# A change to a kernel

A Trainium2 kernel in Tile for eight cores. Each change is traced through the code before it is run; then its result is given, and at the end why.

## The inputs

From the reference program:

~~~python
kernel_name = 'mk_xattn_ffn_d2_seqx_r4_fcbc5c'
~~~

The reference program's inputs, by name, type and shape, before any split over the cores:

~~~text
x: bfloat16 [4, 512, 256]
ctx_1024: bfloat16 [4, 1601, 256]
L0_xattn_gamma_media: bfloat16 [256]
L0_xattn_beta_media: bfloat16 [256]
L0_xattn_gamma_lat: bfloat16 [256]
L0_xattn_beta_lat: bfloat16 [256]
L0_xattn_Wq: bfloat16 [256, 1024]
L0_xattn_bq: bfloat16 [1024]
L0_xattn_Wkv: bfloat16 [256, 2048]
L0_xattn_bkv: bfloat16 [2048]
L0_xattn_Wo: bfloat16 [1024, 256]
L0_xattn_bo: bfloat16 [256]
L0_ffn_w_router: bfloat16 [256, 8]
L0_ffn_w1: bfloat16 [8, 256, 1024]
L0_ffn_w2: bfloat16 [8, 1024, 256]
L0_ffn_bias: bfloat16 [1, 1, 256]
L1_xattn_Wq: bfloat16 [256, 256]
L1_xattn_Wk: bfloat16 [256, 256]
L1_xattn_Wv: bfloat16 [256, 256]
L1_ffn_W1: bfloat16 [8, 256, 1024]
L1_ffn_b1: bfloat16 [8, 1024]
L1_ffn_W2: bfloat16 [8, 1024, 256]
L1_ffn_b2: bfloat16 [8, 256]
L1_ffn_Wr: bfloat16 [256, 8]
L1_ffn_br: bfloat16 [8]
~~~

## The kernel

This version passes the check below.

~~~python
import ml_dtypes
import numpy as np
import concourse.bass as bass
from concourse import mybir
from concourse.libnrt import PhysicalAddress, logical_to_physical_core_id
from concourse.kernels.custom_comms.operand import DstId, remote_transfer
F32 = mybir.dt.float32
BF = mybir.dt.bfloat16
AF = mybir.ActivationFunctionType
ALU = mybir.AluOpType
AX = mybir.AxisListType
PSUM = bass.MemoryType.PSUM
I32 = mybir.dt.int32
POOL = mybir.EngineType.Pool
DVE = mybir.EngineType.DVE
CHIP = [list(range(8))]
EPS = 1e-5
CH0 = [(128 * c, 128) for c in range(16)] + [(2048, 65)]
CT = [(128 * t, 128) for t in range(12)] + [(1536, 65)]
def input_shard_spec():
    b = ("core_a", "core_b")
    return {
        "x": (b, None, None),
        "ctx_1024": (b, None, None),
        "L0_xattn_Wq": (None, "hbm"),
        "L0_xattn_bq": ("hbm",),
        "L0_xattn_Wo": ("hbm", None),
    }
def pair_exchange(tc, recv, send, name):
    with tc.collective(replica_groups=CHIP, shared_outs=[recv], sems=1, alternate_barrier_sems=True) as cc:
        for arm in tc.SwitchCoreId([POOL], n=128):
            lg = arm.logical
            peer = logical_to_physical_core_id(lg ^ 1, arm.node_id_4, trn_type="TRN2")
            pa = PhysicalAddress.from_phys(peer)
            cc.remote_dma_fused([
                remote_transfer(
                    dst_ids=[DstId(rid=pa.rid, pnc=pa.pnc)],
                    dma_engine_mask=0xFFFF,
                    remote_sem=cc.sems[0].sem,
                    src=send,
                    dst=recv,
                )
            ])
        cc.wait_inc(cc.sems[0], 16, acquire=[recv], expected_ns=1200)
def allgather(tc, every, mine, ns=1000):
    with tc.collective(replica_groups=CHIP, shared_outs=[every], sems=1) as cc:
        (recv,) = cc.sems
        inc = cc.remote_dma_broadcast_einops(every, mine, remote_sem=recv, repeat="R p f -> S p R f")
        cc.wait_inc(recv, inc, acquire=[every], expected_ns=ns)
def network(tc, ins, out, consts, pid, flag, safe):
    nc = tc.nc
    half = pid % 2
    V, S, T, G = nc.vector, nc.scalar, nc.tensor, nc.gpsimd
    with (
        tc.tile_pool(name="const", bufs=1) as cp,
        tc.tile_pool(name="w", bufs=1) as wp,
        tc.tile_pool(name="we", bufs=1) as wep,
        tc.tile_pool(name="act", bufs=1) as ap_,
        tc.tile_pool(name="tmp", bufs=3) as tp,
        tc.tile_pool(name="psS", bufs=2, space=PSUM) as psS,
        tc.tile_pool(name="psO", bufs=1, space=PSUM) as psO,
        tc.tile_pool(name="moe", bufs=2) as mp,
        tc.tile_pool(name="psM", bufs=2, space=PSUM) as psM,
    ):
        ctx = cp.tile([128, 13, 256], BF, name="ctx")
        c2d = ins["ctx_1024"][0]
        xt = cp.tile([128, 4, 256], BF, name="xt")
        x2d = ins["x"][0]
        nc.sync.dma_start(out=xt[:, 0:2, :], in_=x2d[bass.ds(half * 256, 256), :].rearrange("(t p) d -> p t d", p=128))
        nc.sync.dma_start(out=xt[:, 2:4, :], in_=x2d[bass.ds(256 - half * 256, 256), :].rearrange("(t p) d -> p t d", p=128))
        def load_ctx(eng, g):
            eng.dma_start(out=ctx[:, 4 * g:4 * g + 4, :], in_=c2d[512 * g:512 * g + 512, :].rearrange("(t p) d -> p t d", p=128))
        load_ctx(nc.scalar, 0)
        ident = cp.tile([128, 128], BF, name="ident")
        nc.sync.dma_start(out=ident[:], in_=consts["ident"][:, :])
        def columns(vecs, name):
            vb = cp.tile([8, 128], BF, name=name + "r")
            res, r0 = [], 0
            for eng, key, n, lo in vecs:
                v = ins["L0_xattn_" + key]
                v = v[:] if lo is None else v[bass.ds(lo, 128 * n)]
                eng.dma_start(out=vb[r0:r0 + n, :], in_=v.rearrange("(c p) -> c p", p=128))
                r0 += n
            vps = psM.tile([128, 512], BF, name="tps", tag="mm")
            T.transpose(vps[:, 0:8], vb[:], ident[:8, :8])
            vf = cp.tile([128, 8], F32, name=name)
            S.copy(vf[:], vps[:, 0:8])
            r0 = 0
            for eng, key, n, lo in vecs:
                res.append(vf[:, r0:r0 + n])
                r0 += n
            return res
        gm, bm, gl, bl = columns([(nc.scalar, k, 2, None) for k in ("gamma_media", "beta_media", "gamma_lat", "beta_lat")], "lnv")
        bq, bk = columns([(nc.gpsimd, "bq", 4, None), (nc.gpsimd, "bkv", 4, half * 512)], "bqk")
        wq = wp.tile([128, 2, 512], BF, name="wq")
        nc.sync.dma_start(out=wq[:], in_=ins["L0_xattn_Wq"].rearrange("(c p) n -> p c n", p=128))
        wk = wp.tile([128, 2, 512], BF, name="wk")
        wkv = ins["L0_xattn_Wkv"].rearrange("(c p) n -> p c n", p=128)
        nc.sync.dma_start(out=wk[:], in_=wkv[:, :, bass.ds(half * 512, 512)])
        load_ctx(nc.sync, 1)
        wv = wp.tile([128, 2, 512], BF, name="wv")
        nc.sync.dma_start(out=wv[:], in_=wkv[:, :, bass.ds(half * 512 + 1024, 512)])
        load_ctx(nc.sync, 2)
        nc.sync.dma_start(out=ctx[0:65, 12, :], in_=c2d[1536:1601, :])
        bv = cp.tile([128, 512], BF, name="bv")
        nc.gpsimd.dma_start(out=bv[:], in_=ins["L0_xattn_bkv"][bass.ds(half * 512 + 1024, 512)].partition_broadcast(128))
        def rowvec(name, v, n):
            t = cp.tile([128, n], BF, name=name)
            nc.sync.dma_start(out=t[:], in_=v.partition_broadcast(128))
            return t
        wraw = {}
        for k in ("Wk", "Wv", "Wq"):
            t = wp.tile([128, 2, 256], BF, name="raw" + k)
            nc.sync.dma_start(out=t[:], in_=ins["L1_xattn_" + k].rearrange("(c p) n -> p c n", p=128))
            wraw[k] = t
        wo = wp.tile([128, 4, 256], BF, name="wo")
        nc.sync.dma_start(out=wo[:], in_=ins["L0_xattn_Wo"].rearrange("(h p) n -> p h n", p=128))
        wr0 = wp.tile([128, 2, 8], BF, name="wr0")
        nc.sync.dma_start(out=wr0[:], in_=ins["L0_ffn_w_router"].rearrange("(c p) e -> p c e", p=128))
        wr1 = wp.tile([128, 2, 8], BF, name="wr1")
        nc.sync.dma_start(out=wr1[:], in_=ins["L1_ffn_Wr"].rearrange("(c p) e -> p c e", p=128))
        tri = cp.tile([128, 128], BF, name="tri")
        nc.sync.dma_start(out=tri[:], in_=consts["tri"][:, :])
        onesb = cp.tile([128, 128], BF, name="onesb")
        G.memset(onesb[:], 1.0)
        b1b = cp.tile([64, 128], BF, name="b1b")
        nc.sync.dma_start(out=b1b[:], in_=ins["L1_ffn_b1"].rearrange("e (c p) -> (e c) p", p=128))
        b2 = cp.tile([8, 256], BF, name="b2")
        nc.sync.dma_start(out=b2[:], in_=ins["L1_ffn_b2"][:, :])
        ones = cp.tile([128, 1], F32, name="ones")
        G.memset(ones[:], 1.0)
        mhalf = cp.tile([128, 16], F32, name="mhalf")
        G.memset(mhalf[:], -0.5)
        wall1 = wep.tile([128, 8, 2, 1024], BF, name="wall1")
        wall2 = wep.tile([128, 8, 8, 256], BF, name="wall2")
        def load_experts(k1, k2):
            for e in range(8):
                nc.sync.dma_start(out=wall1[:, e], in_=ins[k1][e].rearrange("(c p) f -> p c f", p=128))
                nc.sync.dma_start(out=wall2[:, e], in_=ins[k2][e].rearrange("(c p) d -> p c d", p=128))
        load_experts("L0_ffn_w1", "L0_ffn_w2")
        bo = rowvec("bo", ins["L0_xattn_bo"][:], 256)
        fb = rowvec("fb", ins["L0_ffn_bias"][0, 0], 256)
        br = rowvec("br", ins["L1_ffn_br"][:], 8)
        before = cp.tile([128, 8], F32, name="before")
        nc.sync.dma_start(out=before[:], in_=consts["before"][pid, :].partition_broadcast(128))
        iota = cp.tile([128, 256], F32, name="iota")
        nc.sync.dma_start(out=iota[:], in_=consts["iota"][:, :])
        tie = cp.tile([128, 8], F32, name="tie")
        nc.sync.dma_start(out=tie[:], in_=consts["tie"][:, :])
        def mean_var(mv, src, p):
            st = tp.tile([128, 6], F32, name="st", tag="st")
            V.bn_stats(st[:p], src)
            V.bn_aggr(mv, st[:p])
        def mean_vars(items):
            st = tp.tile([128, 4, 6], F32, name="st4", tag="st4")
            for j, (mv, src, p) in enumerate(items):
                V.bn_stats(st[:p, j, :], src)
            for j, (mv, src, p) in enumerate(items):
                V.bn_aggr(mv, st[:p, j, :])
        def rsq(o, v, mul=1.0, add=EPS):
            p, n = o.shape[0], o.shape[1]
            V.tensor_scalar(out=o, in0=v, scalar1=mul, scalar2=add, op0=ALU.mult, op1=ALU.add)
            G.tensor_tensor(out=o, in0=o, in1=mhalf[:p, 0:n], op=ALU.pow)
        def transpose_group(src, tiles, dc):
            ps = psM.tile([128, 512], BF, name="tps", tag="mm")
            w = 0
            for (t, rows) in tiles:
                T.transpose(ps[:, w:w + rows], src[:rows, t, dc * 128:dc * 128 + 128], ident[:rows, :rows])
                w += rows
            return ps, w
        rows = [r for _, r in CT]
        cgroups = [[(4 * g + j, 128) for j in range(4)] for g in range(3)] + [[(12, 65)]]
        kvT = ap_.tile([128, 2, 2113], BF, name="kvT", tag="kvT")
        xh = ap_.tile([128, 4, 256], BF, name="xh", tag="xh")
        chat = ap_.tile([128, 13, 256], BF, name="chat", tag="chat")
        qT = ap_.tile([128, 4, 512], BF, name="qT")
        kT = ap_.tile([128, 4, 2176], BF, name="kT", tag="kT")
        G.memset(kT[:, :, 2113:2176], 0.0)
        vv = ap_.tile([128, 17, 4, 129], BF, name="vv", tag="vv")
        G.memset(vv[:, :, :, 128:129], 1.0)
        startup = tc.manual_schedule(engines={DVE})
        startup.__enter__()
        xmv = tp.tile([128, 4, 2], F32, name="xmv")
        xs = tp.tile([128, 4], F32, name="xs")
        def qproj(h):
            ps = psM.tile([128, 512], F32, name="qps", tag="mm")
            for dc in range(2):
                T.matmul(ps[:], wq[:, dc, 128 * h:128 * h + 128], kvT[:, dc, 0:512], start=dc == 0, stop=dc == 1)
            S.activation(qT[:, h, :], ps[:], AF.Identity, bias=bq[:, h:h + 1])
        def kproj(h, g, eng=None):
            eng = eng or ("v", "s")[(h + g) % 2]
            c0 = 512 * g
            w = min(512, 2113 - c0)
            ps = psM.tile([128, 512], F32, name="kps", tag="mm")
            for dc in range(2):
                T.matmul(ps[:, :w], wk[:, dc, 128 * h:128 * h + 128], kvT[:, dc, c0:c0 + w], start=dc == 0, stop=dc == 1)
            if eng == "v":
                V.tensor_scalar(out=kT[:, h, c0:c0 + w], in0=ps[:, :w], scalar1=bk[:, h:h + 1], scalar2=None, op0=ALU.add)
            else:
                S.activation(kT[:, h, c0:c0 + w], ps[:, :w], AF.Identity, bias=bk[:, h:h + 1])
        def vproj(hp, c):
            o, p = CH0[c]
            ps = psM.tile([128, 512], F32, name="vps", tag="mm")
            for dc in range(2):
                T.matmul(ps[:p, 0:256], kvT[:, dc, o:o + p], wv[:, dc, 256 * hp:256 * hp + 256], start=dc == 0, stop=dc == 1)
            V.tensor_tensor(out=vv[:p, c, 2 * hp:2 * hp + 2, 0:128], in0=ps[:p, 0:256].rearrange("p (h d) -> p h d", h=2),
                            in1=bv[:p, 256 * hp:256 * hp + 256].rearrange("p (h d) -> p h d", h=2), op=ALU.add)
        cmv = tp.tile([128, 13, 2], F32, name="cmv")
        crs = tp.tile([128, 13], F32, name="crs")
        V.memset(cmv[:], 1.0)
        def ctx_stats(g):
            tl = cgroups[g]
            mean_vars([(cmv[:p, t, :], ctx[:p, t, :], p) for (t, p) in tl])
            t0, n = tl[0][0], len(tl)
            rsq(crs[:, t0:t0 + n], cmv[:, t0:t0 + n, 1])
        def ctx_apply(g):
            for (t, p) in cgroups[g]:
                V.tensor_scalar(out=chat[:p, t, :], in0=ctx[:p, t, :], scalar1=cmv[:p, t, 0:1], scalar2=crs[:p, t:t + 1], op0=ALU.subtract, op1=ALU.mult)
            for dc in range(2):
                ps, w = transpose_group(chat, cgroups[g], dc)
                o = 512 + 512 * g
                S.activation(kvT[:, dc, o:o + w], ps[:, :w], AF.Identity, bias=bm[:, dc:dc + 1], scale=gm[:, dc:dc + 1])
        zero = wp.tile([128, 512], BF, name="zero")
        V.memset(zero[:], 0.0)
        warm = psS.tile([128, 2, 512], F32, name="warm", tag="S")
        for _ in range(14):
            T.matmul(warm[:, 0, :], zero[:, 0:128], zero[:], start=True, stop=True)
        ctx_stats(0)
        mean_vars([(xmv[:, t, :], xt[:, t, :], 128) for t in range(4)])
        rsq(xs[:], xmv[:, :, 1], 1.0 + EPS, EPS * EPS)
        ctx_apply(0)
        for t in range(4):
            V.tensor_scalar(out=xh[:, t, :], in0=xt[:, t, :], scalar1=xmv[:, t, 0:1], scalar2=xs[:, t:t + 1], op0=ALU.subtract, op1=ALU.mult)
        for dc in range(2):
            ps, w = transpose_group(xh, [(t, 128) for t in range(4)], dc)
            S.activation(kvT[:, dc, 0:512], ps[:], AF.Identity, bias=bl[:, dc:dc + 1], scale=gl[:, dc:dc + 1])
        qproj(0)
        kproj(0, 0, "s")
        ctx_stats(1)
        startup.__exit__(None, None, None)
        wT = {}
        k1T = ap_.tile([128, 2, 1664], BF, name="k1T")
        G.memset(k1T[:, :, 1601:1664], 0.0)
        v1 = ap_.tile([128, 13, 8, 33], BF, name="v1")
        G.memset(v1[:, :, :, 32:33], 1.0)
        for k in ("Wk", "Wv", "Wq"):
            wT[k] = wp.tile([128, 2, 256], BF, name="T" + k)
        def wtrans(k):
            ps = psM.tile([128, 2, 2, 128], BF, name="wtp", tag="mm")
            for dc in range(2):
                for c in range(2):
                    T.transpose(ps[:, dc, c, :], wraw[k][:, c, 128 * dc:128 * dc + 128], ident[:])
            V.tensor_copy(wT[k][:], ps[:].rearrange("p d c q -> p d (c q)"))
        cxT = ap_.tile([128, 2, 1601], BF, name="cxT", tag="chat")
        def rawT(g):
            ps = psM.tile([128, 2, 512], BF, name="rtp", tag="mm")
            w = 0
            for (t, p) in cgroups[g]:
                for dc in range(2):
                    T.transpose(ps[:, dc, w:w + p], ctx[:p, t, dc * 128:dc * 128 + 128], ident[:p, :p])
                w += p
            S.copy(cxT[:, :, 512 * g:512 * g + w], ps[:, :, :w])
        def k1proj(g):
            c0 = 512 * g
            w = min(512, 1601 - c0)
            ps = psS.tile([128, 2, 512], F32, name="k1p", tag="S")
            for co in range(2):
                for dc in range(2):
                    T.matmul(ps[:, co, :w], wT["Wk"][:, dc, 128 * co:128 * co + 128], cxT[:, dc, c0:c0 + w], start=dc == 0, stop=dc == 1)
            S.copy(k1T[:, :, c0:c0 + w], ps[:, :, :w])
        def v1proj(g):
            ps = psS.tile([128, 4, 256], F32, name="v1p", tag="S")
            for j, (t, p) in enumerate(cgroups[g]):
                o = 128 * t
                for dc in range(2):
                    T.matmul(ps[:p, j, :], cxT[:, dc, o:o + p], wT["Wv"][:, dc, :], start=dc == 0, stop=dc == 1)
            n, p = len(cgroups[g]), cgroups[g][0][1]
            S.copy(v1[:p, 4 * g:4 * g + n, :, 0:32].rearrange("p c h d -> p (c h) d"), ps[:p, 0:n, :].rearrange("p c (h d) -> p (c h) d", h=8))
        b1f = cp.tile([128, 64], F32, name="b1f")
        def b1trans():
            ps = psM.tile([128, 512], BF, name="tps", tag="mm")
            T.transpose(ps[:, 0:64], b1b[:], ident[:64, :64])
            V.tensor_copy(b1f[:], ps[:, 0:64])
        F = {0: [], 1: [], 2: [], 3: []}
        F[0] = [lambda h=h: qproj(h) for h in (1, 2, 3)] + [lambda g=g: kproj(1, g) for g in range(5)]
        a = [lambda c=c: vproj(1, c) for c in range(17)]
        b = [lambda g=g: kproj(2, g) for g in range(5)]
        F[1] = a[:6] + b[0:1] + a[6:9] + b[1:2] + a[9:12] + b[2:3] + a[12:15] + b[3:4] + a[15:] + b[4:]
        prep = [lambda k=k: wtrans(k) for k in ("Wk", "Wv", "Wq")] + [b1trans]
        prep += [lambda g=g: rawT(g) for g in range(4)]
        F[3] = prep
        prep = [lambda g=g: k1proj(g) for g in range(4)] + [lambda g=g: v1proj(g) for g in range(4)]
        F[2] = [lambda g=g: kproj(3, g) for g in range(5)]
        oT = ap_.tile([128, 4, 512], BF, name="oT")
        xb = ap_.tile([128, 2, 256], F32, name="xb")
        for t in range(2):
            G.tensor_tensor(out=xb[:, t, :], in0=xt[:, t, :], in1=bo[:], op=ALU.add)
        lall = ap_.tile([128, 8, 2], F32, name="lall")
        l1all = ap_.tile([128, 2, 8], F32, name="l1all")
        def l0_finish(h, part, ops):
            rl = tp.tile([128, 2, 1], F32, name="rl")
            on = tp.tile([128, 2, 128], BF, name="on")
            o3 = ops[:, 0:258].rearrange("p (q d) -> p q d", q=2)
            V.reciprocal(rl[:], o3[:, :, 128:129])
            V.tensor_tensor(out=on[:], in0=o3[:, :, 0:128], in1=rl[:].broadcast_to([128, 2, 128]), op=ALU.mult)
            ps = psM.tile([128, 512], BF, name="tps", tag="mm")
            for q in range(2):
                T.transpose(ps[:, 128 * q:128 * q + 128], on[:, q, :], ident[:])
            V.tensor_copy(oT[:, h, 256 * part:256 * part + 256], ps[:, 0:256])
            V.tensor_copy(lall[:, 2 * h + part, :], o3[:, :, 128:129].rearrange("p q o -> p (q o)"))
        def safe_attn(q, keys, n, scale, o, vals, first):
            mx = tp.tile([128, 8], F32, name="mx")
            starts = list(range(0, n, 512))
            for i, c0 in enumerate(starts):
                w = min(512, n - c0)
                sp = psS.tile([128, 2, 512], F32, name="ssp", tag="S")
                T.matmul(sp[:, 0, :w], q, keys(c0, w), start=True, stop=True)
                V.tensor_reduce(out=mx[:, i:i + 1], in_=sp[:, 0, :w], axis=AX.X, op=ALU.max)
            nm = tp.tile([128, 1], F32, name="snm")
            V.tensor_reduce(out=nm[:], in_=mx[:, 0:len(starts)], axis=AX.X, op=ALU.max)
            V.tensor_scalar(out=nm[:], in0=nm[:], scalar1=-float(scale), scalar2=None, op0=ALU.mult)
            for c0 in starts:
                w = min(512, n - c0)
                sp = psS.tile([128, 2, 512], F32, name="ssp", tag="S")
                T.matmul(sp[:, 0, :w], q, keys(c0, w), start=True, stop=True)
                pq = tp.tile([128, 2, 512], BF, name="spq", tag="pt")
                S.activation(pq[:, 0, :w], sp[:, 0, :w], AF.Exp, bias=nm[:], scale=float(scale))
                for d in range(0, w, 128):
                    p = min(128, w - d)
                    ps = psM.tile([128, 512], BF, name="tps", tag="mm")
                    T.transpose(ps[:p, 0:128], pq[:, 0, d:d + p], ident[:])
                    V.tensor_copy(pq[:p, 1, 0:128], ps[:p, 0:128])
                    T.matmul(o, pq[:p, 1, 0:128], vals((c0 + d) // 128, p), start=(first and c0 + d == 0), stop=(c0 + d + 128 >= n), skip_group_check=True)
        send = ap_.tile([128, 2, 256], BF, name="send", tag="send")
        recv = ap_.tile([128, 2, 256], BF, name="recv")
        units = [(1, 0), (0, 0), (1, 1), (0, 1), (1, 2), (1, 3), (0, 2), (0, 3)]
        obank = {}
        def bank(u):
            if u not in obank:
                obank[u] = psO.tile([128, 512], F32, name="ops", tag="O%d" % (u % 2))
            return obank[u]
        def av(pt, group):
            for j, (u, c) in enumerate(group):
                h, p = units[u][1], CH0[c][1]
                for q in range(2):
                    T.matmul(bank(u)[:, 129 * q:129 * q + 129], pt[:p, j, 128 * q:128 * q + 128], vv[:p, c, h, :],
                             start=(c == 0 and q == 0), stop=(c == 16), skip_group_check=True)
                if c == 16:
                    unit_end(u)
        def unit_end(u):
            part, h = units[u]
            l0_finish(h, part, bank(u))
            if h < 3:
                return
            if part == 1:
                ps = psM.tile([128, 2, 256], F32, name="ops2", tag="mm")
            for t in range(2):
                if part == 0:
                    ownp.append(psM.tile([128, 2, 256], F32, name="ops2", tag="mm"))
                    ps = ownp[t]
                for k in range(4):
                    T.matmul(ps[:, t, :], oT[:, k, 256 * part + 128 * t:256 * part + 128 * t + 128], wo[:, k, :], start=(k == 0), stop=(k == 3))
            if part == 1:
                V.tensor_copy(send[:], ps[:])
                pair_exchange(tc, recv[:], send[:], "ex0")
        ownp = []
        if safe:
            for g in range(1, 4):
                ctx_stats(g)
                ctx_apply(g)
            for g in range(1, 5):
                kproj(0, g)
            for c in range(17):
                vproj(0, c)
            for h in range(4):
                for f in F[h]:
                    f()
            for u, (part, h) in enumerate(units):
                for q in range(2):
                    c0 = 256 * part + 128 * q
                    safe_attn(qT[:, h, c0:c0 + 128], lambda c0, w: kT[:, h, c0:c0 + w], 2113, 128 ** -0.5,
                              bank(u)[:, 129 * q:129 * q + 129], lambda c, p: vv[:p, c, h, :], q == 0)
                unit_end(u)
        else:
            for h in range(2):
                fill = list(F[h])
                nf = len(fill)
                pend = None
                done = 0
                both = (bank(2 * h + 1), bank(2 * h))
                def av2(pt, c, j):
                    p = CH0[c][1]
                    for qt in (2, 3, 0, 1):
                        T.matmul(both[qt // 2][:, 129 * (qt % 2):129 * (qt % 2) + 129], pt[:p, j, 128 * qt:128 * qt + 128], vv[:p, c, h, :],
                                 start=(c == 0 and qt % 2 == 0), stop=(c == 16), skip_group_check=True)
                for i, c in enumerate(range(0, 17, 2)):
                    if h == 0:
                        g = i // 2
                        if i % 2 == 0 and g < 4:
                            kproj(0, g + 1, "s")
                        elif i % 2 == 1 and g < 3:
                            ctx_apply(g + 1)
                            if g < 2:
                                ctx_stats(g + 2)
                    sp = psS.tile([128, 2, 512], F32, name="sp", tag="S")
                    pt = tp.tile([128, 2, 512], BF, name="pt", tag="pt")
                    nj = min(2, 17 - c)
                    for j in range(nj):
                        o, p = CH0[c + j]
                        T.matmul(sp[:p, j, :], kT[:, h, o:o + p], qT[:, h, :], start=True, stop=True)
                    p = CH0[c][1]
                    S.activation(pt[:p, 0:nj, :], sp[:p, 0:nj, :], AF.Exp, scale=float(128 ** -0.5))
                    if h == 0:
                        for j in range(nj):
                            vproj(0, c + j)
                    if pend is not None:
                        for j in range(2):
                            av2(pend[0], pend[1] + j, j)
                    pend = (pt, c)
                    tgt = nf * (i + 1) // 9
                    while done < tgt:
                        fill[done]()
                        done += 1
                av2(pend[0], 16, 0)
                for u in (2 * h, 2 * h + 1):
                    unit_end(u)
            chunks = [(u, c) for u in range(4, 8) for c in range(17)]
            fills = []
            pend = []
            plan = {4: F[2], 5: [], 6: F[3], 7: []}
            for i in range(0, 68, 4):
                group = chunks[i:i + 4]
                for (u, c) in group:
                    if c == 0:
                        while fills:
                            fills.pop(0)()
                        fills = list(plan[u])
                        per = (len(fills) + 3) // 4
                sp = psS.tile([128, 4, 256], F32, name="sp", tag="S")
                pt = tp.tile([128, 4, 256], BF, name="pt", tag="pt")
                for j, (u, c) in enumerate(group):
                    part, h = units[u]
                    T.matmul(sp[:, j, :], kT[:, h, 128 * c:128 * c + 128], qT[:, h, 256 * part:256 * part + 256], start=True, stop=True)
                S.activation(pt[:], sp[:], AF.Exp, scale=float(128 ** -0.5))
                pend.append((pt, group))
                if len(pend) > 1:
                    av(*pend.pop(0))
                for _ in range(per):
                    if fills:
                        fills.pop(0)()
            for w in pend:
                av(*w)
        for f in prep:
            f()
        for t in range(2):
            V.tensor_tensor(out=xb[:, t, :], in0=xb[:, t, :], in1=recv[:, t, :], op=ALU.add)
        x1 = [ap_.tile([128, 256], F32, name="x1_%d" % t) for t in range(2)]
        def prime(func, src):
            scr = tp.tile([128, 1], F32, name="scr")
            S.activation(scr[:], src, func)
        def keep_warm(rhs, n):
            wt = psS.tile([128, 2, 512], F32, name="warm", tag="S")
            for _ in range(n):
                T.matmul(wt[:, 0, 0:rhs.shape[-1]], zero[:, 0:128], rhs, start=True, stop=True)
        def norm_T(xin, tag, t):
            mv = tp.tile([128, 1, 2], F32, name="mv")
            mean_var(mv[:, 0, :], xin[:], 128)
            r = tp.tile([128, 1], F32, name="rstd")
            rsq(r[:], mv[:, :, 1])
            xn = ap_.tile([128, 256], BF, name="xn_%d" % t)
            V.tensor_scalar(out=xn[:], in0=xin[:], scalar1=mv[:, 0, 0:1], scalar2=r[:], op0=ALU.subtract, op1=ALU.mult)
            hT = ap_.tile([128, 2, 128], BF, name="hT_%d" % t)
            ps = psM.tile([128, 512], BF, name="tps", tag="mm")
            for dc in range(2):
                T.transpose(ps[:, 128 * dc:128 * dc + 128], xn[:, 128 * dc:128 * dc + 128], ident[:])
            V.tensor_copy(hT[:], ps[:, 0:256].rearrange("p (c q) -> p c q", c=2))
            return hT, xn
        def norm_pair(xin, add):
            mv = [tp.tile([128, 1, 2], F32, name="mv") for _ in range(2)]
            r = [tp.tile([128, 1], F32, name="rstd") for _ in range(2)]
            xn = [ap_.tile([128, 256], BF, name="xn_%d" % t) for t in range(2)]
            hT = [ap_.tile([128, 2, 128], BF, name="hT_%d" % t) for t in range(2)]
            with tc.manual_schedule(engines={DVE}):
                for t in range(2):
                    add(t)
                    mean_var(mv[t][:, 0, :], xin[t][:], 128)
                    rsq(r[t][:], mv[t][:, :, 1])
                for t in range(2):
                    V.tensor_scalar(out=xn[t][:], in0=xin[t][:], scalar1=mv[t][:, 0, 0:1], scalar2=r[t][:], op0=ALU.subtract, op1=ALU.mult)
            for t in range(2):
                ps = psM.tile([128, 512], BF, name="tps", tag="mm")
                for dc in range(2):
                    T.transpose(ps[:, 128 * dc:128 * dc + 128], xn[t][:, 128 * dc:128 * dc + 128], ident[:])
                V.tensor_copy(hT[t][:], ps[:, 0:256].rearrange("p (c q) -> p c q", c=2))
            return hT, xn
        def logits_of(hT, wr):
            ps = psM.tile([128, 8], F32, name="lps", tag="mm")
            for dc in range(2):
                T.matmul(ps[:], hT[:, dc, :], wr[:, dc, :], start=dc == 0, stop=dc == 1)
            return ps
        def bcol(e, f):
            return b1f[:, 8 * e + f:8 * e + f + 1] if isinstance(e, int) else b1f[:, bass.ds(e * 8 + f, 1)]
        def col(ap, e):
            return ap[:, e:e + 1] if isinstance(e, int) else ap[:, bass.ds(e, 1)]
        def moe_sel(jb):
            sel = tp.tile([128, 2, 128], BF, name="sel")
            for t in range(2):
                V.tensor_scalar(out=sel[:, t, :], in0=jb[3], scalar1=jb[0](t), scalar2=None, op0=ALU.is_equal)
            return sel
        def moe_selw(jb):
            selw = tp.tile([128, 2, 128], BF, name="selw")
            for t in range(2):
                V.tensor_scalar(out=selw[:, t, :], in0=jb[3], scalar1=jb[0](t), scalar2=jb[1](t), op0=ALU.is_equal, op1=ALU.mult)
            return selw
        def moe_gather(sel, xn):
            hps = psM.tile([128, 2, 128], F32, name="hps", tag="mm")
            for dc in range(2):
                for t in range(2):
                    T.matmul(hps[:, dc, :], xn[t][:, 128 * dc:128 * dc + 128], sel[:, t, :], start=t == 0, stop=t == 1)
            hg = mp.tile([128, 2, 128], BF, name="hg")
            V.tensor_copy(hg[:], hps[:])
            return hg
        def moe_turn(selw):
            tps = psM.tile([128, 512], BF, name="tps", tag="mm")
            for t in range(2):
                T.transpose(tps[:, 128 * t:128 * t + 128], selw[:, t, :], ident[:])
            selT = mp.tile([128, 2, 128], BF, name="selT")
            V.tensor_copy(selT[:], tps[:, 0:256].rearrange("p (t q) -> p t q", t=2))
            return selT
        def moe_up(layer, jb, hg):
            sp = psS.tile([128, 8, 128], F32, name="hp", tag="S")
            for f in range(8):
                for dc in range(2):
                    T.matmul(sp[:, f, :], jb[4][0](dc, f), hg[:, dc, :], start=dc == 0, stop=dc == 1)
            hh = tp.tile([128, 8, 128], BF, name="hh", tag="hb")
            if layer == 0:
                S.activation(hh[:], sp[:], AF.Gelu_apprx_tanh)
            else:
                for f in range(8):
                    S.activation(hh[:, f, :], sp[:, f, :], AF.Gelu, bias=jb[2](f))
            return hh
        def moe_out(hh, weights, spare=False):
            yps = psM.tile([128, 512], F32, name="yps2", tag="mm") if spare else psO.tile([128, 512], F32, name="yps", tag="O1")
            for f in range(8):
                T.matmul(yps[:, 0:256], hh[:, f, :], weights[1](f), start=f == 0, stop=f == 7)
            ys = mp.tile([128, 256], BF, name="ys")
            V.tensor_copy(ys[:], yps[:, 0:256])
            return ys
        def moe_combine(ys, selT, acc, first, last):
            for t in range(2):
                T.matmul(acc[:, t, :], selT[:, t, :], ys[:], start=(first and t == 0), stop=last, skip_group_check=True)
        def job(e, rankm, wgt):
            w = (lambda dc, f: wall1[:, e, dc, 128 * f:128 * f + 128], lambda f: wall2[:, e, f, :])
            return (lambda t: col(rankm[t], e), lambda t: col(wgt[t], e), lambda f: bcol(e, f), iota[:, 0:128], w)
        def experts(layer, jobs, xn, acc, first, gates, late):
            sel = [moe_sel(jobs[0]), moe_sel(jobs[1])]
            hg = moe_gather(sel[0], xn)
            hh = moe_up(layer, jobs[0], hg)
            hg = moe_gather(sel[1], xn)
            gates()
            selw = moe_selw(jobs[0])
            sel = moe_sel(jobs[2])
            selT = moe_turn(selw)
            selw = moe_selw(jobs[1])
            n = None
            held = None
            e = 0
            while n is None or e < n:
                if e + 1 < len(jobs):
                    nT = moe_turn(selw)
                    nh = moe_up(layer, jobs[e + 1], hg)
                if e + 2 < len(jobs):
                    hg = moe_gather(sel, xn)
                    if e + 3 < len(jobs):
                        sel = moe_sel(jobs[e + 3])
                    selw = moe_selw(jobs[e + 2])
                if e == 1:
                    late()
                    n = len(jobs)
                if layer == 0 and e == 6:
                    prime(AF.Exp, nh[:, 7, 127:128])
                ys = moe_out(hh, jobs[e][4], n is not None and e + 1 == n)
                if n is not None and e + 2 == n:
                    held = (ys, selT)
                else:
                    if held:
                        moe_combine(*held, acc, False, False)
                    moe_combine(ys, selT, acc, first and e == 0, n is not None and e + 1 == n)
                hh, selT = nh, nT
                e += 1
        def overflow(layer, xn, rankm, wgt, xo, plan, first):
            nov, order = plan[0], plan[1]
            why = "expert count"
            rn = nc.values_load(nov[0:1, 0:1], min_val=0, max_val=8, skip_runtime_bounds_check_because=why)
            with tc.If(rn > first):
                with tc.For_i(first, rn, 1) as i:
                    e = nc.values_load(order[0:1, bass.ds(i, 1)], min_val=0, max_val=7, skip_runtime_bounds_check_because=why)
                    w = (lambda dc, f: wall1[:, bass.ds(e, 1), dc, 128 * f:128 * f + 128], lambda f: wall2[:, bass.ds(e, 1), f, :])
                    jb = (lambda t: col(rankm[t], e), lambda t: col(wgt[t], e), lambda f: bcol(e, f), iota[:, 128:256], w)
                    hh = moe_up(layer, jb, moe_gather(moe_sel(jb), xn))
                    selT = moe_turn(moe_selw(jb))
                    acc = psM.tile([128, 2, 256], F32, name="acce", tag="mm")
                    moe_combine(moe_out(hh, w), selT, acc, True, True)
                    for t in range(2):
                        V.tensor_tensor(out=xo[t][:], in0=xo[t][:], in1=acc[:, t, :], op=ALU.add)
        def ranks0(M, cps):
            T.matmul(cps[:, 0, :], tri[:], M[0][:], start=True, stop=True, skip_group_check=True)
            T.matmul(cps[:, 1, :], onesb[:], M[0][:], start=False, stop=False, skip_group_check=True)
            T.matmul(cps[:, 2, :], onesb[:], M[0][:], start=False, stop=False, skip_group_check=True)
            return cps
        def ranks1(M, cps):
            T.matmul(cps[:, 1, :], tri[:], M[1][:], start=False, stop=True, skip_group_check=True)
            T.matmul(cps[:, 2, :], onesb[:], M[1][:], start=False, stop=True, skip_group_check=True)
            rk = ap_.tile([128, 3, 8], F32, name="rk")
            V.tensor_copy(rk[:], cps)
            return rk
        def plan_of(rk, first):
            ov = tp.tile([128, 8], F32, name="ov")
            V.tensor_scalar(out=ov[:], in0=rk[:, 2, :], scalar1=128.5, scalar2=None, op0=ALU.is_gt)
            nf = tp.tile([128, 1], F32, name="nf")
            V.tensor_reduce(out=nf[:], in_=ov[:], axis=AX.X, op=ALU.add)
            nov = ap_.tile([128, 1], I32, name="nov")
            V.tensor_copy(nov[:], nf[:])
            ct = tp.tile([128, 8], F32, name="ct")
            V.tensor_tensor(out=ct[:], in0=rk[:, 2, :], in1=tie[:], op=ALU.add)
            mx = tp.tile([128, 8], F32, name="ovm")
            V.max(mx[:], ct[:])
            idx = tp.tile([128, 8], mybir.dt.uint32, name="ovi")
            V.max_index(idx[:], mx[:], ct[:])
            order = ap_.tile([128, 8], I32, name="order")
            V.tensor_copy(order[:], idx[:])
            if first:
                V.scalar_tensor_tensor(out=ov[:], in0=ct[:], scalar=mx[:, 0:1], in1=ov[:], op0=ALU.is_equal, op1=ALU.mult)
            return nov, order, ov
        def pick(oh, ap, shape, name):
            tmp = tp.tile(shape, F32, name=name + "m")
            V.tensor_tensor(out=tmp[:], in0=ap, in1=oh[:].unsqueeze(1).broadcast_to(shape), op=ALU.mult)
            o = ap_.tile(shape[:2], F32, name=name)
            V.tensor_reduce(out=o[:], in_=tmp[:], axis=AX.X, op=ALU.add)
            return o
        with tc.high_priority():
            M, ex, rs, w0, x2, xn0 = [], [], [], [], [], []
            hTs, xn0 = norm_pair(x1, lambda t: V.tensor_tensor(out=x1[t][:], in0=xb[:, t, :], in1=ownp[t][:, t, :], op=ALU.add))
            for t in range(2):
                hT = hTs[t]
                lps = logits_of(hT, wr0)
                lg = lps
                m8 = tp.tile([128, 8], F32, name="m8")
                V.max(m8[:], lg[:])
                Mt = ap_.tile([128, 8], BF, name="M%d" % t)
                V.tensor_scalar(out=Mt[:], in0=lg[:], scalar1=m8[:, 1:2], scalar2=None, op0=ALU.is_ge)
                nm = tp.tile([128, 1], F32, name="nm")
                V.tensor_scalar(out=nm[:], in0=m8[:, 0:1], scalar1=-1.0, scalar2=None, op0=ALU.mult)
                et = ap_.tile([128, 8], F32, name="ex%d" % t)
                sm = ap_.tile([128, 1], F32, name="sm%d" % t)
                S.activation(et[:], lg[:], AF.Exp, bias=nm[:], accum_out=sm[:])
                M.append(Mt)
                ex.append(et)
                rs.append(sm)
                if t == 1:
                    prime(AF.Gelu_apprx_tanh, et[:, 0:1])
                w0.append(ap_.tile([128, 8], F32, name="w0_%d" % t))
                x2.append(ap_.tile([128, 256], F32, name="x2_%d" % t))
            wg0 = [w[:] for w in w0]
            cps0 = ranks0(M, psO.tile([128, 512], F32, name="cps0", tag="O1")[:, 0:24].rearrange("p (a e) -> p a e", a=3))
            with tc.manual_schedule(engines={DVE}):
                rk = ranks1(M, cps0)
                rankm = [rk[:, t, :] for t in range(2)]
                cnts = ap_.tile([128, 8, 8], F32, name="cnts")
                allgather(tc, cnts[:], rk[:, 2, :])
                def gates0():
                    base = tp.tile([128, 8], F32, name="base")
                    tmpc = tp.tile([128, 8, 8], F32, name="tmpc")
                    for t in range(2):
                        V.reciprocal(rs[t][:], rs[t][:])
                        V.scalar_tensor_tensor(out=w0[t][:], in0=ex[t][:], scalar=rs[t][:], in1=M[t][:], op0=ALU.mult, op1=ALU.mult)
                    V.tensor_tensor(out=tmpc[:], in0=cnts[:], in1=before[:].unsqueeze(2).broadcast_to([128, 8, 8]), op=ALU.mult)
                    V.tensor_reduce(out=base[:], in_=tmpc[:].rearrange("p r e -> p e r"), axis=AX.X, op=ALU.add)
                    grank = tp.tile([128, 2, 8], F32, name="grank")
                    for t in range(2):
                        V.tensor_tensor(out=grank[:, t, :], in0=rk[:, t, :], in1=base[:], op=ALU.add)
                        V.scalar_tensor_tensor(out=w0[t][:], in0=grank[:, t, :], scalar=0.0, in1=w0[t][:], op0=ALU.is_lt, op1=ALU.mult)
                jobs0 = [job(e, rankm, wg0) for e in range(8)]
        acc = psO.tile([128, 2, 256], F32, name="acc", tag="O0")
        plans = []
        for t in range(2):
            G.tensor_tensor(out=x1[t][:], in0=x1[t][:], in1=fb[:], op=ALU.add)
        with tc.manual_schedule(engines={DVE}):
            experts(0, jobs0, xn0, acc, True, gates0, lambda: plans.append(plan_of(rk, False)))
        plan = plans[0]
        overflow(0, xn0, rankm, wg0, x1, plan, 0)
        load_experts("L1_ffn_W1", "L1_ffn_W2")
        x3 = [ap_.tile([128, 256], F32, name="x3_%d" % t) for t in range(2)]
        q1j = [ap_.tile([128, 2, 2, 2, 128], BF, name="q1_%d" % j, tag=("xh", "chat")[j]) for j in range(2)]
        for j in range(2):
            G.memset(q1j[j][:], 0.0)
        q1s = [[q1j[j][:, t] for j in range(2)] for t in range(2)]
        def q1proj(t, hT1):
            ps = psM.tile([128, 2, 128], F32, name="qps", tag="mm")
            for co in range(2):
                for dc in range(2):
                    T.matmul(ps[:, co, :], wT["Wq"][:, dc, 128 * co:128 * co + 128], hT1[:, dc, :], start=dc == 0, stop=dc == 1)
            for co in range(2):
                for r in range(4):
                    cp_ = V.tensor_copy if r < 2 or co == 1 else S.copy
                    cp_(q1s[t][r // 2][32 * r:32 * r + 32, co, r % 2, :], ps[32 * r:32 * r + 32, co])
        o1s = []
        def av1(t, pt, units):
            for j, (hp, c) in enumerate(units):
                p = CT[c][1]
                for i in range(2):
                    h = 2 * hp + i
                    T.matmul(o1s[t][:, h, :], pt[:p, j, i, :], v1[:p, c, h, :], start=(c == 0 and h == 0), stop=(c == 12), skip_group_check=True)
        def attn1_end(t):
            o3 = o1s[t]
            rl = tp.tile([128, 8, 1], F32, name="rl1")
            V.reciprocal(rl[:], o3[:, :, 32:33])
            on1 = tp.tile([128, 8, 32], F32, name="on1")
            V.tensor_tensor(out=on1[:], in0=o3[:, :, 0:32], in1=rl[:].broadcast_to([128, 8, 32]), op=ALU.mult)
            V.tensor_tensor(out=x3[t][:], in0=x2[t][:], in1=on1[:].rearrange("p h d -> p (h d)"), op=ALU.add)
            V.tensor_copy(l1all[:, t, :], o3[:, :, 32:33].rearrange("p h o -> p (h o)"))
        lastp = []
        def attention1(done):
            hTs, _ = norm_pair(x2, lambda t: V.tensor_tensor(out=x2[t][:], in0=x1[t][:], in1=acc[:, t, :], op=ALU.add))
            for t in range(2):
                q1proj(t, hTs[t])
            for t in range(2):
                ops = psO.tile([128, 512], F32, name="ops1", tag="O%d" % t)
                o1s.append(ops[:, 0:264].rearrange("p (h d) -> p h d", h=8))
            if safe:
                for t in range(2):
                    for h in range(8):
                        r = 32 * (h % 4)
                        safe_attn(q1s[t][h % 4 // 2][r:r + 32, h // 4, h % 2, :], lambda c0, w: k1T[r:r + 32, h // 4, c0:c0 + w], 1601, 32 ** -0.5,
                                  o1s[t][:, h, :], lambda c, p: v1[:p, c, h, :], h == 0)
                    done(t)
                return
            units = [(hp, c) for hp in range(4) for c in range(13)]
            work = [(t, units[u:u + 4]) for t in range(2) for u in range(0, 52, 4)]
            pend = []
            for i, (t, us) in enumerate(work):
                sp = psS.tile([128, 4, 2, 128], F32, name="sp1", tag="S")
                pt = tp.tile([128, 4, 2, 128], BF, name="pt1", tag="pt")
                for j, (hp, c) in enumerate(us):
                    T.matmul(sp[:, j], k1T[:, hp // 2, 128 * c:128 * c + 128], q1s[t][hp % 2][:, hp // 2, :, :], start=True, stop=True)
                S.activation(pt[:], sp[:], AF.Exp, scale=float(32 ** -0.5))
                pend.append((t, pt, us))
                if len(pend) > 2:
                    av1(*pend.pop(0))
                if i == 14:
                    done(0)
            for w in pend:
                av1(*w)
            lastp.append(pt[:].rearrange("p j i q -> p (j i q)")[:, 512:1024])
            done(1)
        xn1, w1g, wTs, M1 = [], [], [], []
        def router1(t):
            hT, xn = norm_T(x3[t], "m1", t)
            xn1.append(xn)
            if t == 1:
                keep_warm(xn[:], 3)
            lps = logits_of(hT, wr1)
            if t == 1:
                keep_warm(hT[:].rearrange("p c q -> p (c q)"), 6)
            lg = ap_.tile([128, 8], F32, name="lg1_%d" % t)
            V.tensor_tensor(out=lg[:], in0=lps[:], in1=br[:], op=ALU.add)
            m8 = ap_.tile([128, 8], F32, name="m81_%d" % t)
            V.max(m8[:], lg[:])
            Mt = ap_.tile([128, 8], BF, name="M%d" % t)
            V.tensor_scalar(out=Mt[:], in0=lg[:], scalar1=m8[:, 1:2], scalar2=None, op0=ALU.is_ge)
            M1.append(Mt)
            nm = tp.tile([128, 1], F32, name="nm1")
            V.tensor_scalar(out=nm[:], in0=m8[:, 0:1], scalar1=-1.0, scalar2=None, op0=ALU.mult)
            et = ap_.tile([128, 8], F32, name="ex1_%d" % t)
            S.activation(et[:], lg[:], AF.Exp, bias=nm[:])
            lgs1.append(et)
        lgs1 = []
        def gates1(t):
            et = lgs1[t]
            Mt = M1[t]
            wg = ap_.tile([128, 8], F32, name="w1g%d" % t)
            sm = tp.tile([128, 1], F32, name="sm1")
            V.tensor_tensor(out=wg[:], in0=Mt[:], in1=et[:], op=ALU.mult)
            V.tensor_reduce(out=sm[:], in_=wg[:], axis=AX.X, op=ALU.add)
            V.reciprocal(sm[:], sm[:])
            V.tensor_scalar(out=wg[:], in0=wg[:], scalar1=sm[:], scalar2=None, op0=ALU.mult)
            w1g.append(wg[:])
            wb = tp.tile([128, 8], BF, name="wb")
            V.tensor_copy(wb[:], wg[:])
            wps = psM.tile([128, 512], BF, name="tps", tag="mm")
            T.transpose(wps[0:8, 0:128], wb[:], ident[:])
            wTt = ap_.tile([8, 128], BF, name="wTt%d" % t)
            V.tensor_copy(wTt[:], wps[0:8, 0:128])
            wTs.append(wTt)
        rks = []
        def after1(t):
            if t == 1 and lastp:
                keep_warm(lastp[0], 11)
            attn1_end(t)
            router1(t)
            if t == 0:
                rks.append(ranks0(M1, psM.tile([128, 3, 8], F32, name="cps", tag="mm")[:]))
                gates1(0)
            else:
                with tc.manual_schedule(engines={DVE}):
                    rks.append(ranks1(M1, rks[0]))
                    rm = [rks[1][:, t, :] for t in range(2)]
                    jobs1.extend(job(e, rm, w1g) for e in range(8))
        jobs1 = []
        attention1(after1)
        rk1 = rks[1]
        rankm1 = [rk1[:, t, :] for t in range(2)]
        plans1 = []
        acc1 = psO.tile([128, 2, 256], F32, name="acc", tag="O0")
        def gates1b():
            gates1(1)
            for t in range(2):
                T.matmul(acc1[:, t, :], wTs[t][:], b2[:], start=t == 0, stop=False, skip_group_check=True)
        def ninth():
            plan1 = plan_of(rk1, True)
            plans1.append(plan1)
            wx = ap_.tile([128, 2, 2113], BF, name="wx", tag="kvT")
            wxf = wx[:].rearrange("p a b -> p (a b)")
            wx1 = wxf[:, 0:2048].rearrange("p (c f) -> p c f", c=2)
            wx2 = wxf[:, 2048:4096].rearrange("p (c d) -> p c d", c=8)
            ex = nc.values_load(plan1[1][0:1, 0:1], engines=[mybir.EngineType.SP], min_val=0, max_val=7, skip_runtime_bounds_check_because="an argmax of 8")
            nc.sync.dma_start(out=wx1, in_=ins["L1_ffn_W1"][bass.ds(ex, 1)].rearrange("e (c p) f -> p (e c) f", p=128))
            nc.sync.dma_start(out=wx2, in_=ins["L1_ffn_W2"][bass.ds(ex, 1)].rearrange("e (c p) d -> p (e c) d", p=128))
            oh = plan1[2]
            r9 = pick(oh, rk1[:, 0:2, :], [128, 2, 8], "r9")
            w9t = ap_.tile([128, 2, 8], F32, name="w9t")
            for t in range(2):
                V.tensor_copy(w9t[:, t, :], w1g[t])
            w9 = pick(oh, w9t[:], [128, 2, 8], "w9")
            b9 = pick(oh, b1f[:].rearrange("p (e f) -> p f e", e=8), [128, 8, 8], "b9")
            jobs1.append((lambda t: r9[:, t:t + 1], lambda t: w9[:, t:t + 1], lambda f: b9[:, f:f + 1], iota[:, 128:256],
                          (lambda dc, f: wx1[:, dc, 128 * f:128 * f + 128], lambda f: wx2[:, f, :])))
        with tc.manual_schedule(engines={DVE}):
            experts(1, jobs1, xn1, acc1, False, gates1b, ninth)
        plan1 = plans1[0]
        if not safe:
            lg_ = tp.tile([128, 32], F32, name="lcheck")
            V.tensor_copy(lg_[:, 0:16], lall[:].rearrange("p a b -> p (a b)"))
            V.tensor_copy(lg_[:, 16:32], l1all[:].rearrange("p a b -> p (a b)"))
            ok = tp.tile([128, 32], F32, name="ok")
            V.tensor_scalar(out=ok[:], in0=lg_[:], scalar1=1e30, scalar2=None, op0=ALU.is_le)
            V.scalar_tensor_tensor(out=ok[:], in0=lg_[:], scalar=1e-30, in1=ok[:], op0=ALU.is_ge, op1=ALU.mult)
            okm = ap_.tile([128, 1], F32, name="okm")
            V.tensor_reduce(out=okm[:], in_=ok[:], axis=AX.X, op=ALU.min)
            oks = ap_.tile([128, 8, 1], F32, name="oks")
            allgather(tc, oks[:], okm[:])
            V.tensor_reduce(out=okm[:], in_=oks[:].rearrange("p r o -> p (r o)"), axis=AX.X, op=ALU.min)
            okp = psM.tile([1, 1], F32, name="okp", tag="mm")
            T.matmul(okp[:], okm[:], ones[:, 0:1], start=True, stop=True)
            V.tensor_copy(flag[:], okp[:])
        overflow(1, xn1, rankm1, w1g, x3, plan1, 1)
        every = ap_.tile([128, 2, 8, 256], BF, name="every", tag="vv")
        mine = ap_.tile([128, 2, 256], BF, name="mine", tag="send")
        o3d = out.rearrange("b s d -> (b s) d").rearrange("(r t p) d -> t p r d", p=128, t=2)
        for t in range(2):
            V.tensor_tensor(out=mine[:, t, :], in0=x3[t][:], in1=acc1[:, t, :], op=ALU.add)
        with tc.collective(replica_groups=CHIP, shared_outs=[every[:, t] for t in range(2)], sems=2) as cc:
            incs = [cc.remote_dma_broadcast_einops(every[:, t], mine[:, t, :], remote_sem=cc.sems[t], repeat="R p f -> S p R f") for t in range(2)]
            for t in range(2):
                cc.wait_inc(cc.sems[t], incs[t], acquire=[every[:, t]], expected_ns=2000)
        for t in range(2):
            nc.sync.dma_start(out=o3d[t][:, 0:4], in_=every[:, t, 0:4])
            nc.scalar.dma_start(out=o3d[t][:, 4:8], in_=every[:, t, 4:8])
def kernel(tc, ins, outs):
    nc = tc.nc
    consts = {
        "ident": nc.inline_tensor(np.eye(128).astype(ml_dtypes.bfloat16), name="ident_c"),
        "tri": nc.inline_tensor((np.triu(np.ones((128, 128)), 1) - 512 * np.eye(128)).astype(ml_dtypes.bfloat16), name="tri_c"),
        "before": nc.inline_tensor(np.tril(np.ones((8, 8), np.float32), -1), name="before_c"),
        "iota": nc.inline_tensor(np.broadcast_to(np.arange(-512, -256, dtype=np.float32), (128, 256)).copy(), name="iota_c"),
        "tie": nc.inline_tensor(np.broadcast_to(np.arange(8, 0, -1, dtype=np.float32) / 16, (128, 8)).copy(), name="tie_c"),
    }
    pid = nc.partition_id()
    with tc.tile_pool(name="flag", bufs=1) as fp:
        flag = fp.tile([1, 1], I32, name="flag")
        network(tc, ins, outs[0], consts, pid, flag, False)
        rv = nc.values_load(flag[0:1, 0:1], min_val=0, max_val=128, skip_runtime_bounds_check_because="a count of partitions")
        with tc.If(rv < 128):
            network(tc, ins, outs[0], consts, pid, flag, True)
~~~

## The check

Each version is built for the chip and then run in the instruction-level simulator with its race detector on. The run must end, and the outputs must be finite and agree with the reference within bounds. A version can fail by a data race, a semaphore race, a deadlock, NaN or inf, wrong values, a read of memory that it has not written, or a refusal by the build. The simulator fills memory that was never written with NaN and refuses most reads of bytes that still belong to an earlier tile. Tile gives a tile its slot at its first write; tiles of one tag take their slots in the order in which the code first writes them, while other ready work may be reordered; a deadlock over slots is found when the kernel is built.

## Change 1, to the kernel above

~~~diff
--- before.py
+++ after.py
@@ -267,7 +267,7 @@
             for co in range(2):
                 for dc in range(2):
                     T.matmul(ps[:, co, :w], wT["Wk"][:, dc, 128 * co:128 * co + 128], cxT[:, dc, c0:c0 + w], start=dc == 0, stop=dc == 1)
-            S.copy(k1T[:, :, c0:c0 + w], ps[:, :, :w])
+            (G.tensor_copy if g == 0 else S.copy)(k1T[:, :, c0:c0 + w], ps[:, :, :w])
         def v1proj(g):
             ps = psS.tile([128, 4, 256], F32, name="v1p", tag="S")
             for j, (t, p) in enumerate(cgroups[g]):
~~~

### Trace

1. The diff has one hunk, in `k1proj`. The line `S.copy(k1T[:, :, c0:c0 + w], ps[:, :, :w])` becomes `(G.tensor_copy if g == 0 else S.copy)(...)`. It touches the evacuation of `ps` (pool `psS`, tag "S", two slots, `[128, 2, 512]` F32) into `k1T` (`[128, 2, 1664]` BF in SBUF). No shape, tag, semaphore or index changes; only the issuing engine does, and only for g = 0.

2. Which calls take the new branch? `prep = [lambda g=g: k1proj(g) for g in range(4)] + [...]` gives g = 0, 1, 2, 3. For g = 0: `c0 = 0`, `w = min(512, 1601) = 512`, so the call is `G.tensor_copy(k1T[:, :, 0:512], ps[:, :, :512])`. For g = 1 and 2, `w = 512` on `S.copy`. For g = 3, `c0 = 1536`, `w = 65` on `S.copy`. So exactly one instruction per trace of `network` moves to GpSimd.

3. Does that call get traced at all? The list `prep` is assigned first with the `wtrans`, `b1trans` and `rawT` items, stored in `F[3]`, and then rebound to the `k1proj` and `v1proj` items. After the if/else on `safe`, `for f in prep: f()` runs in both branches. `kernel` calls `network(..., False)` and, under `tc.If(rv < 128)`, `network(..., True)`. The instruction is therefore built unconditionally in the first trace and again in the second, whatever the data.

4. Where does the source operand live? `ps = psS.tile([128, 2, 512], F32, name="k1p", tag="S")` and `tc.tile_pool(name="psS", bufs=2, space=PSUM)`. One partition holds 2 × 512 × 4 = 4096 bytes, that is two PSUM banks of 2 KiB. The matmuls `T.matmul(ps[:, co, :w], ...)` write one bank for each `co`. The copy's input is therefore a PSUM access pattern on the GpSimd queue.

5. Can GpSimd read it? The Trainium skill's page on PSUM gives GpSimd neither a read nor a write path to PSUM, and says that an operation of that engine with a PSUM operand fails the back end's verifier. The name `G` is `nc.gpsimd`, from `V, S, T, G = nc.vector, nc.scalar, nc.tensor, nc.gpsimd`, so the engine is fixed by the code; it is not `nc.any`, which could be routed elsewhere. Tile orders accesses and allocates slots, but nothing in this line lets it move an explicit `nc.gpsimd` instruction to another engine.

6. Is there an existing use in the kernel where `G` reads PSUM, which would contradict step 5? The other uses are `G.memset` on `onesb`, `ones`, `mhalf`, `kT`, `vv`, `k1T`, `v1` and `q1j`; `G.tensor_tensor` in `rsq`, with `o` and `mhalf` in SBUF; `G.tensor_tensor` for `xb` from `xt` and `bo`; and for `x1` with `fb`. Every operand there is a tile of `cp`, `tp` or `ap_`, all SBUF pools. The DMAs on `nc.gpsimd` go from DRAM to SBUF. The changed line is the sole PSUM operand on this engine.

7. Would the rest of the line hold up by itself? The destination `k1T[:, :, 0:512]` lies in SBUF and both shapes are [128, 2, 512]. The memset `G.memset(k1T[:, :, 1601:1664], 0.0)` covers columns 1601 to 1663, disjoint from 0 to 511. The reader in attention is `k1T[:, hp // 2, 128 * c:128 * c + 128]`, whose dependence Tile tracks on the tile whichever engine writes. The slot of `ps` is released after its accessors, so the next `k1p` of tag "S" two turns later would wait on GpSimd in place of ScalarE. No cycle arises: that copy depends only on the four matmuls before it. These points leave order and data intact; the fault is the operand's memory alone.

8. Weighing: no race, deadlock or wrong value appears from the change of queue. One instruction on every build carries a PSUM source on GpSimd, which has no PSUM port, and it is present independent of schedule and of input. The forecast is that the build refuses the kernel at the operand check for that `tensor_copy`, before any simulation starts.

Verdict before the run: the build refuses it (chance of passing: 2 in 100).

### Result

The version was refused by the build.

~~~text
ValueError: I-1395 (InstTensorCopy): ins[0], tensor 'k1p_1390', is in PSUM, which the Pool engine (nc.gpsimd) cannot read or write, and the compiler refuses it. Issue this instruction on nc.vector or nc.scalar, or give it a tensor in SBUF
~~~

## Why change 1 failed

Another version passed the same check. Against the failing version:

~~~diff
--- before.py
+++ after.py
@@ -263,13 +263,13 @@
         def k1proj(g):
             c0 = 512 * g
             w = min(512, 1601 - c0)
-            ps = psS.tile([128, 2, 512], F32, name="k1p", tag="S")
+            ps = psS.tile([128, 2, 512], F32, name="k1p", tag="S") if g < 3 else psO.tile([128, 2, 256], F32, name="k1q", tag="O0")
             for co in range(2):
                 for dc in range(2):
                     T.matmul(ps[:, co, :w], wT["Wk"][:, dc, 128 * co:128 * co + 128], cxT[:, dc, c0:c0 + w], start=dc == 0, stop=dc == 1)
-            (G.tensor_copy if g == 0 else S.copy)(k1T[:, :, c0:c0 + w], ps[:, :, :w])
+            S.copy(k1T[:, :, c0:c0 + w], ps[:, :, :w])
         def v1proj(g):
-            ps = psS.tile([128, 4, 256], F32, name="v1p", tag="S")
+            ps = psS.tile([128, 4, 256], F32, name="v1p", tag="S") if g < 3 else psO.tile([128, 2, 256], F32, name="v1q", tag="O0")
             for j, (t, p) in enumerate(cgroups[g]):
                 o = 128 * t
                 for dc in range(2):
~~~

The rule comes from the Trainium skill's PSUM page and is repeated in the message: GpSimd has no path to PSUM, for reading or writing. In `k1proj` the tile `ps = psS.tile([128, 2, 512], F32, name="k1p", tag="S")` comes from `psS`, opened with `space=PSUM`. The changed line `(G.tensor_copy if g == 0 else S.copy)(k1T[:, :, c0:c0 + w], ps[:, :, :w])` hands that tile to `G`, which is `nc.gpsimd`.

The call with g = 0 stands in `prep`, run by `for f in prep: f()` outside the `safe` test, so the first call of `network` already creates it. The message names `InstTensorCopy`, its `ins[0]`, the tensor `k1p_1390` and the Pool engine. That pins the source operand; the destination `k1T` is in SBUF and is not objected to. Only g = 0 selects `G`, so one copy per `network` call is at fault.

In the repair, `S.copy(k1T[:, :, c0:c0 + w], ps[:, :, :w])` for every g removes the fault. It is a cure: ScalarE may read PSUM, and the engine is the one used in the original passing kernel. The lines that send g = 3 to `psO` tag "O0" for `k1q` and `v1q` have no part in it, since the original passed with all four groups on tag "S".

On a chip. The build refuses this version, so no program exists and nothing reaches a chip.

The trace in hindsight. The forecast was right. Step 5 decided it, joining the PSUM source from step 4 to the fixed engine `G`; the message names the same operand and engine. The recounts hold: w is 512, 512, 512 and 65; one partition of the tile is 2 × 512 × 4 = 4096 bytes, two banks; four matmuls precede the copy. The list of `G` uses in step 6 is complete for memsets and tensor operations, all on SBUF tiles. The result settles that the refusal comes at the build. Step 7's reasoning that slots and order would hold with the copy on GpSimd was not run. The trace named no second fault.

To carry over. When a copy or elementwise instruction is moved to `nc.gpsimd`, look up the pool of each operand: a tile from a pool opened with `space=PSUM` makes the instruction illegal, even if only one loop index takes that branch.
